# A change to a kernel

A Trainium2 kernel in raw Bass. Each change is traced through the code before it is run; then its result is given, and at the end why.

## The inputs

From the reference program:

~~~python
kernel_name = 'mk_vit_tower_cls_d1_tok_img768_r4_acf3f7'
~~~

The reference program's inputs, by name, type and shape:

~~~text
x: float32 [64, 3, 224, 224]
cls_tok: float32 [1, 1, 192]
L0_tok_ln_gamma: float32 [3840]
L0_tok_ln_beta: float32 [3840]
L0_tok_W: float32 [3840, 192]
L0_tok_b: float32 [192]
L0_attn_W_qkv: float32 [192, 576]
L0_attn_b_qkv: float32 [576]
L0_attn_W_out: float32 [192, 192]
L0_attn_b_out: float32 [192]
L0_ffn_switch_w: float32 [192, 8]
L0_ffn_switch_b: float32 [8]
L0_ffn_w1: float32 [8, 192, 768]
L0_ffn_b1: float32 [8, 768]
L0_ffn_w2: float32 [8, 768, 192]
L0_ffn_b2: float32 [8, 192]
~~~

## The kernel

This version passes the check below. Parts that the changes do not touch are left out, as marked.

~~~python
from contextlib import ExitStack
import concourse.bass as bass
from concourse import mybir
F32, F16, U32 = mybir.dt.float32, mybir.dt.float16, mybir.dt.uint32
ALU, ACT, AX = mybir.AluOpType, mybir.ActivationFunctionType, mybir.AxisListType
P = 128
IMAGES, SIDE, PATCH, CH = 64, 14, 16, 3
PATCHES = SIDE * SIDE
TOK = PATCHES + 1
REST = PATCHES - P
D, HEADS, HD = 192, 12, 16
TERMS = PATCH * PATCH * CH * 5
# ... lines 13 to 15 left out
EXPERTS, FF = 8, 768
NTOK = IMAGES * TOK
CAP = int(1.25 * NTOK / EXPERTS)
REC = 196
EPS = 1e-5
SCALE = 64.0
NF = D + EXPERTS
W_SW, W_V = 2 * D, 2 * D + EXPERTS
NW = 3 * D + EXPERTS
REST2 = REST + 2
FAR = float(1 << 22)
PT = 2 * P
PAIRS = (NTOK + EXPERTS * (PT - 1)) // PT
REGION = (NTOK // P + 3) * P
DUMMY = EXPERTS * REGION
CHUNK = NTOK // 16
FT = FF // P
# ... lines 33 to 35 left out
K_BLOCK, K_BEFORE, K_UPTO, K_IOTA, K_IOTA256, K_SEL, K_TAIL = 0, 128, 256, 384, 512, 640, 648
K_FIRST, K_UPPER, K_REGION, K_EXPERT, K_PAD, K_POWER, K_BOUND, K_SCALE, N_CONST3 = 656, 657, 658, 659, 660, 661, 666, 671, 672
def after(*steps):
    done, total = {}, 0
    for s in steps:
        name, n = s if isinstance(s, tuple) else (s, 1)
        total += n
        done[name] = total
    return done
PLAN = after("bits", ("again", 2), "onef", ("pe_e", 2), "b1_lo", "n_cnt", "power1", "n_e", "ntile", "dn", "power2", "end", "tails", "start", "sel_a", "vrow", "sel", ("vals", 2), "power3", "power4", "flags",
             ("rows", 2),
             "g_cnt", "tie", "tied", "room", "lim", "cut_cnt", "lo_prob", "val_lo", "cut", "vals_all", "tables")
SUMS = after("n", "end", "tail", "rows", "powers", "g", "before", "cut", "table")
# ... lines 49 to 51 left out
def starts(s):
    return isinstance(s, int) and s < 0
# ... lines 54 to 60 left out
def wait(eng, sem, value):
    if not (isinstance(value, int) and value <= 0):
        eng.wait_ge(sem, value)
def build(nc, xt, wraw, graw, braw, tokb, cls, wqkv, bqkv, wout, bout, wsw, bsw, w1, b1, w2, b2, consts, consts3, out):
    ctx = ExitStack()
    with ctx:
        sb = lambda name, shape, dt=F32: area.enter_context(nc.sbuf_tensor(name, shape, dt))
        area = ctx
        S = Sems(nc, ctx)
# ... lines 70 to 75 left out
        rec = sb("rec", [P, 2, 2, REC])
# ... lines 77 to 79 left out
        c3 = sb("c3", [P, N_CONST3])
        b1c = sb("b1c", [P, EXPERTS * FF // P])
        ps = ctx.enter_context(nc.psum_tensor("ps", [P, 8, 512], F32))
# ... lines 83 to 141 left out
        records = nc.dram_tensor("records", (DUMMY + PT, REC), F32).ap()
        bflat = nc.dram_tensor("bflat", (2, EXPERTS * FF), F16).ap()
        half6 = ps[:, 6, :].bitcast(F16).rearrange("p (s c) -> p s c", c=256)
        half7 = ps[:, 7, :].bitcast(F16).rearrange("p (s c) -> p s c", c=256)
        full7 = ps[:, 7, :].rearrange("p (s c) -> p s c", c=256)
        early.close()
        area = ctx
        onef = sb("onef", [P, P])
        cols = {n: sb(n, [P, 1]) for n in ("cnt", "n_e", "ntile", "end", "start", "vrow", "lo", "stepc", "cand", "below", "room", "lim", "cutc", "prob")}
        dn = sb("dn", [P, EXPERTS])
        powers = sb("powers", [P, POWERS])
# ... lines 153 to 158 stand in the diff
        rowt = sb("rowt", [P, PAIRS], U32)
        expt = sb("expt", [P, PAIRS], U32)
        tct = sb("tct", [P, 2, PAIRS])
        f1 = sb("f1", [P, 2, 2, FF])
        b1s = sb("b1s", [P, 2, EXPERTS * FF // P], F16)
        f2 = sb("f2", [P, 2, FT, D])
        fb2 = sb("fb2", [P, EXPERTS, D])
        w1s = sb("w1s", [P, EXPERTS, 4 * FF], F16)
        w2s = sb("w2s", [P, EXPERTS, FT * 2 * D], F16)
        xn4 = sb("xn4", [P, 4, 2, D])
        st4 = sb("st4", [P, 2, 2, 2, 256], F16)
        xt4 = sb("xt4", [P, 2, 4, PT], F16)
        hf = sb("hf", [P, 2, FT * PT])
        hh = sb("hh", [P, 2, FT * PT], F16)
        hl = sb("hl", [P, 2, FT * PT], F16)
        small = sb("small", [P, 2, 12])
        keepp = sb("keepp", [P, 4, 2, 2])
        xr = sb("xr", [P, 8, 2, REC])
        area = counting = ctx.enter_context(ExitStack())
        pe_e = sb("pe_e", [P, CHUNK])
        scr = sb("scr", [P, CHUNK])
        tied = sb("tied", [P, CHUNK])
# ... lines 181 to 197 left out
        def images_of(s):
            n = [s - k for k in range(5)]
            return n, [not isinstance(x, int) or 0 <= x < IMAGES for x in n]
        def filling(s):
            return isinstance(s, int) and s <= 4
        def embeds(s):
            return not isinstance(s, int) or s + 1 < IMAGES
        def upto(n):
            return min(n, IMAGES) if isinstance(n, int) else n
        @block.sync
        def _(sp):
# ... lines 209 to 218 left out
            sp.dma_start(brow0[:, :], tokb.partition_broadcast(P)).then_inc(S["tb_in"], 16)
# ... lines 220 to 237 left out
            sp.dma_start(bsb[:, :], bsw.rearrange("(a n) -> a n", a=1).partition_broadcast(P)).then_inc(S["wf_in"], 16)
            sp.dma_start(cst[:, C_COS:C_MULT], consts[:, C_COS:C_MULT]).then_inc(S["cs_in"], 16)
            sp.dma_start(c3[:, :], consts3).then_inc(S["c3_in"], 16)
            sp.dma_start(b1c[:, :], b1.rearrange("e (a n) -> (e a) n", a=16)).then_inc(S["c3_in"], 16)
            def image_in(s, p, half):
                (a, b, m, c, d), (on_a, on_b, on_m, on_c, on_d) = images_of(s)
                if embeds(s) and not starts(s):
# ... lines 245 to 249 left out
                    sp.dma_start(xb[:, 1 - p, :, 0:PATCHES], xt[bass.ds(s + 1, 1), :, :, :].rearrange("g p k t -> (g p) k t")).then_inc(S[f"x_in{1 - p}"], 16)
                if on_a:
                    sp.wait_ge(S["ho"], 2 * (a + 1))
                    carried(sp)
                    sp.dma_start(hp[bass.ds(PATCHES * a, P), :], hx[:, p, 0, :]).then_inc(S[f"hp_out{p}"], 16)
                    sp.dma_start(hp[bass.ds(PATCHES * a + P, REST), :], hx[0:REST, p, 1, :]).then_inc(S[f"hp_out{p}"], 16)
                if on_c:
# ... lines 257 to 260 left out
                    sp.dma_start(hr[:, 1 - p, 0, :], hp[bass.ds(PATCHES * c, P), :]).then_inc(S[f"hr_in{1 - p}"], 16)
                    sp.dma_start(hr[0:REST, 1 - p, 1, :], hp[bass.ds(PATCHES * c + P, REST), :]).then_inc(S[f"hr_in{1 - p}"], 16)
            run_images(sp, image_in)
        @block.gpsimd
        def _(pool):
# ... lines 266 to 279 left out
            def step(s, p, half):
                (a, b, m, c, d), (on_a, on_b, on_m, on_c, on_d) = images_of(s)
                def pixels_low():
                    if embeds(s):
# ... lines 284 to 286 left out
                        pool.tensor_tensor(xs[:, 1, at, 0:PATCHES], xb[:, 1 - p, at, 0:PATCHES], xs[:, 0, at, 0:PATCHES], ALU.subtract).then_inc(S["xs_lo1"], 1)
                def pixels():
                    if embeds(s):
# ... lines 290 to 292 left out
                        pool.tensor_tensor(part(0), part(0), part(KT // 2), ALU.add).then_inc(S["sqh"], 1)
                        pool.wait_ge(S["sqh"], 2 * s + 3)
                        pool.tensor_tensor(xsq[:, 0:2, 0:PATCHES], xsq[:, 0:2, 0:PATCHES], xsq[:, 2:4, 0:PATCHES], ALU.add).then_inc(S["sqh"], 1)
                        pool.wait_ge(S["sqh"], 2 * s + 4)
                        pool.tensor_tensor(xss[:, 0:PATCHES], xsq[:, 0, 0:PATCHES], xsq[:, 1, 0:PATCHES], ALU.add).then_inc(S["sqs"], 1)
# ... lines 298 to 306 left out
                def numbers():
                    if on_d:
                        wait(pool, S[f"sc_done{p}"], 32 * (half - 2))
                        carried(pool)
                        pool.tensor_copy(rec[:, p, :, REC - 1].bitcast(U32), tokn[:, :]).then_inc(S["tok"], 1)
                        pool.wait_ge(S["tok"], 2 * d + 1)
                        carried(pool)
                        pool.tensor_scalar(tokn[:, :], tokn[:, :], float(TOK), None, ALU.add).then_inc(S["tok"], 1)
                def rstd_2():
                    if on_d:
                        pool.wait_ge(S["ln2_mv"], 2 * (d + 1))
                        carried(pool)
                        pool.tensor_scalar(mve[:, 1, :], mv[:, 1, :, 1], EPS, None, ALU.add).then_inc(S["ln2_var"], 1)
# ... lines 320 to 570 left out
        def _(pe):
# ... lines 572 to 574 left out
            def bias(k):
                pe.wait_ge(S[f"w_in{k}"], 16)
                for n in range(SHIFTS):
                    rows = KP if n == 0 else FULL
                    last = pe.matmul(ps[:, 4, 0:D], gb[0:rows, 1, k, n:n + 1].broadcast_to([rows, P]), wr[0:rows, k, n, :],
# ... lines 580 to 591 left out
            def weights():
                pe.wait_ge(S["ws_in"], 16 * 13)
                for k in range(2):
                    o, at = ps[:, k, 0:NW // 2], slice(NW // 2 * k, NW // 2 * (k + 1))
                    pe.matmul(o, ones[:, :], wstage[:, 0, at], start=True, stop=False)
                    pe.matmul(o, ones[0:64, :], wstage[0:64, 1, at], start=False, stop=True).then_inc(S["prep_ps"], 1)
                pe.wait_ge(S["wf_in"], 16 * 4)
                pe.wait_ge(S["c_in"], 32)
                for i, n in enumerate((P, 65)):
                    pe.transpose(ps[:, 2, i * P:i * P + n], wf32[0:n, i, 0:P], ident[0:n, 0:n])
                    pe.transpose(ps[0:64, 3, i * P:i * P + n], wf32[0:n, i, P:D], ident[0:n, 0:n]).then_inc(S["prep_ps"], 1)
                pe.wait_ge(S["prep"], PREP["wot"])
                for i, n in enumerate((P, 65)):
                    o = ps[0:n, 2, 256 + i * EXPERTS:256 + (i + 1) * EXPERTS]
                    pe.matmul(o, wot[:, 0, i * P:i * P + n], wstage[:, 0, W_SW:W_V], start=True, stop=False)
                    pe.matmul(o, wot[0:64, 1, i * P:i * P + n], wstage[0:64, 1, W_SW:W_V], start=False, stop=True).then_inc(S["prep_ps"], 1)
                pe.wait_ge(S["mem"], 1)
                pe.wait_ge(S["prep"], PREP["wfold"])
            def turn_full(x, end):
                for t, n in enumerate((P, REST2)):
                    pe.transpose(full7[:, 0, t * P:t * P + n], x[0:n, t, 0:P], ident[0:n, 0:n])
                    last = pe.transpose(full7[0:end - P, 1, t * P:t * P + n], x[0:n, t, P:end], ident[0:n, 0:n])
                return last
            def stacked(o, q, t, c, n):
                for i, (a, w) in enumerate(((0, 0), (0, 1), (1, 0), (2, 2), (3, 3))):
                    last = pe.matmul(o, t1[:, q, a, t * P:(t + 1) * P], wst[:, w, c:c + n], start=(i == 0), stop=(i == 4))
                return last
            def pairs(q, w, u, half):
                for i in range(3):
                    h = HEADS * w + 2 * (3 * u + i)
                    for t, n in enumerate((P, REST2)):
                        last = pe.transpose(half[:, i, t * P:t * P + n], qks[0:n, q, t, h:h + 2, :, :].rearrange("p h s r -> p (h s r)"), idh[0:n, 0:n])
                return last
            def step(s, p, half):
                (a, b, m, c, d), (on_a, on_b, on_m, on_c, on_d) = images_of(s)
                def embed(i):
                    if embeds(s):
# ... lines 629 to 636 left out
                        for k in range(KT // 2 * half_k, KT // 2 * (half_k + 1)):
                            for j, (a, w) in enumerate(((0, 0), (0, 1), (1, 0))):
                                last = pe.matmul(ps[:, 6, t * 256:t * 256 + D + 1], xs[:, a, k, t * P:(t + 1) * P], wfs[:, w, k, :],
# ... lines 640 to 655 left out
                def scores_t(u):
                    if on_c:
                        pe.wait_ge(S["q2_cp"], 2 * c + (1 if u < 3 else 2))
                        wait(pe, S["exp"], 6 * c + u)
                        for kt in range(2):
                            for i in range(2):
                                r = slice(64 * i, 64 * i + 64)
                                last = pe.matmul(ps[:, 2 + i, kt * TOK:(kt + 1) * TOK], kms[r, 1 - p, u, kt * P:(kt + 1) * P], q2t[r, u, 0:TOK],
                                                 start=True, stop=True)
                        last.then_inc(S["st_ps"], 1)
                def weighted(g):
                    if on_c:
# ... lines 668 to 673 left out
                        for kt in range(2):
                            n = P if kt == 0 else TOK - P
                            for i in range(4):
                                last = pe.matmul(ps[32 * i:32 * i + 32, 5, 0:TOK], va[0:n, 1 - p, kt, 4 * g + i, :], pt[0:n, kt, 4 * g + i, :],
                                                 start=(kt == 0), stop=(kt == 1), tile_position=(0, 32 * i))
                        last.then_inc(S["ctx_ps"], 1)
                def context(u):
                    if on_c:
# ... lines 682 to 684 left out
                        for g in range(3):
                            last = pe.transpose(ps[:, 5, g * P:(g + 1) * P], ctxt[:, g, u * P:(u + 1) * P], ident)
# ... lines 687 to 691 left out
                def context_out():
                    if on_c:
                        pe.wait_ge(S["t2_cp"], c + 1)
                        pe.wait_ge(S["cn"], 2 * (c + 1))
                        for t in range(2):
                            o = ps[:, 5, t * NF:(t + 1) * NF]
                            pe.matmul(o, t2[:, 0, t * P:(t + 1) * P], wf32[:, 0, :], start=True, stop=False)
                            last = pe.matmul(o, t2[0:65, 1, t * P:(t + 1) * P], wf32[0:65, 1, :], start=False, stop=True)
                        last.then_inc(S["wo_ps"], 1)
                def values():
                    if on_m:
# ... lines 703 to 705 left out
                        for t in range(2):
                            last = stacked(ps[:, 4, t * NF:(t + 1) * NF], p, t, W_SW, NF)
# ... lines 708 to 726 left out
                def maxima(u):
                    if on_m:
                        pe.wait_ge(S["q_cp"], 2 * m + (1 if u < 3 else 2))
                        wait(pe, S["s_max"], 6 * m + u)
                        for q in range(2):
                            for i in range(2):
                                r = slice(64 * i, 64 * i + 64)
                                last = pe.matmul(ps[:, i, q * TOK:(q + 1) * TOK], qt[r, u, q * P:(q + 1) * P], kms[r, p, u, 0:TOK], start=True, stop=True)
# ... lines 735 to 745 left out
                def arrive():
                    if on_a:
# ... lines 748 to 750 left out
                        for t, n in enumerate((P, REST2)):
                            for c, src in enumerate((s1[0:n, t, 0, 0:P], s1[0:n, t, 1, 0:P], s1[0:n, t, 1, P:256], s1[0:n, t, 0, P:256])):
                                last = pe.transpose(half6[:, c, t * P:t * P + n], src, idh[0:n, 0:n])
                        last.then_inc(S["t1_ps"], 1)
                def prefix():
                    if on_d:
# ... lines 757 to 761 left out
                        for t in range(2):
                            o = ps[:, 4, 256 + t * EXPERTS:256 + (t + 1) * EXPERTS]
                            pe.matmul(o, trih[:, :], oh[:, p, t, :], start=True, stop=False)
                            last = pe.matmul(o, oneh[:, :], cum[:, p, t, :], start=False, stop=True)
# ... lines 766 to 840 left out
        def _(dve):
# ... lines 842 to 881 left out
            def weights():
                for n in range(2):
                    at = slice(NW // 2 * n, NW // 2 * (n + 1))
                    dve.wait_ge(S["prep_ps"], PREP_PS["wsum"] - 1 + n)
                    for k in range(2):
                        dve.scalar_tensor_tensor(out=wstage[:, k, at], in0=ps[:, n, 0:NW // 2], scalar=-1.0 / D, in1=wstage[:, k, at], op0=ALU.mult,
                                                 op1=ALU.add).then_inc(S["prep"], 1)
                dve.wait_ge(S["prep_ps"], PREP_PS["wo_turn"])
                dve.tensor_copy(wot[:, 0, :], ps[:, 2, 0:D + 1]).then_inc(S["prep"], 1)
                dve.tensor_copy(wot[0:64, 1, :], ps[0:64, 3, 0:D + 1]).then_inc(S["prep"], 1)
                dve.wait_ge(S["prep"], PREP["wcent"])
                dve.wait_ge(S["wst_hi"], 3)
                dve.tensor_tensor(wst[:, 1, :], wstage[:, 0, :], wst[:, 0, :], ALU.subtract).then_inc(S["prep"], 1)
                dve.tensor_tensor(wst[0:64, 3, :], wstage[0:64, 1, :], wst[0:64, 2, :], ALU.subtract).then_inc(S["prep"], 1)
                dve.tensor_tensor(wst[96:P, 3, :], wstage[96:P, 2, :], wst[96:P, 3, :], ALU.subtract).then_inc(S["prep"], 1)
                for i, n in enumerate((P, 65)):
                    dve.wait_ge(S["prep_ps"], PREP_PS["wo_sw"])
                    dve.tensor_copy(wf32[0:n, i, D:NF], ps[0:n, 2, 256 + i * EXPERTS:256 + (i + 1) * EXPERTS]).then_inc(S["prep"], 1)
                dve.wait_ge(S["wf_in"], 16 * 4)
                dve.wait_ge(S["cs_in"], 16)
                dve.wait_ge(S["prep"], PREP["wfold"])
            class Norm:
                def __init__(self, x, i, n, name):
                    self.x, self.i, self.n, self.name = x, i, n, name
                def sums(self):
# ... lines 907 to 913 left out
            def step(s, p, half):
# ... lines 915 to 979 left out
                def sums(u):
# ... lines 981 to 992 left out
                def route(n):
# ... lines 994 to 998 left out
                    elif n == 1:
                        dve.wait_ge(S["route"], 12 * d + 1)
                        wait(dve, S["le"], d)
                        dve.tensor_tensor(ld[:, :, :], lg, wide(lmx[:, :]), ALU.subtract).then_inc(S["route"], 1)
# ... lines 1003 to 1016 left out
                    elif n == 6:
                        dve.wait_ge(S["le"], d + 1)
                        dve.tensor_reduce(lmx[:, :], le[:, :, :], AX.X, ALU.add).then_inc(S["route"], 1)
# ... lines 1020 to 1022 left out
                    elif n == 8:
                        dve.wait_ge(S["prefix"], d + 1)
                        dve.tensor_tensor(sl[:, :, :], ps[:, 4, 256:256 + 2 * EXPERTS].rearrange("p (t e) -> p t e", t=2),
                                          cst[:, C_SLOT:C_SLOT + EXPERTS].unsqueeze(1).broadcast_to([P, 2, EXPERTS]), ALU.add).then_inc(S["route"], 1)
# ... lines 1027 to 1029 left out
                    elif n == 10:
                        dve.wait_ge(S["route"], 12 * d + 10)
                        dve.tensor_reduce(slot[:, :], sl2[:, :, :], AX.X, ALU.add).then_inc(S["route"], 1)
                    elif n == 11:
                        dve.wait_ge(S["route"], 12 * d + 11)
                        dve.tensor_tensor(idx[:, p, :], slot[:, :], cst[:, C_FAR:C_FAR + 2], ALU.add).then_inc(S["route"], 1)
                def sums1():
                    if on_a:
                        dve.wait_ge(S["ho"], 2 * (a + 1))
                        norm1.sums()
# ... lines 1040 to 1042 left out
                def scaled_low():
                    if on_a:
                        wait(dve, S["t1_ps"], a)
                        for t in range(2):
                            dve.wait_ge(S["s1_hi"], 3 * a + 1 + t)
                            dve.scalar_tensor_tensor(out=s1[:, t, 1, 0:D], in0=hx[:, p, t, :], scalar=rstd1[:, t:t + 1], in1=s1[:, t, 0, 0:D],
                                                     op0=ALU.mult, op1=ALU.subtract).then_inc(S["s1_lo"], 1)
                def added():
                    if on_d:
# ... lines 1052 to 1055 left out
                        dve.tensor_tensor(rec[:, p, :, 0:D], two[:, :, 0:D], hr[:, p, :, :], ALU.add).then_inc(S["h2"], 1)
                        dve.wait_ge(S["near"], 2 * (d + 1))
                        wait(dve, S["lgm"], d)
                        dve.tensor_tensor(lga[:, :, :], two[:, :, D:NF], near[:, p, :, :], ALU.add).then_inc(S["lga"], 1)
                def sums2():
                    if on_d:
                        dve.wait_ge(S["h2"], d + 1)
                        wait(dve, S["rec_m"], d)
                        norm2.sums()
# ... lines 1065 to 1067 left out
                if filling(s):
# ... lines 1069 to 1093 left out
                    sums(0)
# ... lines 1095 to 1097 left out
                    sums(1)
# ... lines 1099 to 1109 left out
                else:
# ... lines 1111 to 1129 left out
                    sums(0)
# ... lines 1131 to 1135 left out
                    sums(1)
# ... lines 1137 to 1151 left out
            run_images(dve, step, weights)
# ... lines 1153 to 1155 left out
        def run_tiles(eng, step):
            for s in range(8):
                step(s, s % 2, s, 0)
            whole = (PAIRS - 8) // 8
            with eng.Fori(0, whole) as i:
                for r in range(8):
                    step(8 * i + (8 + r), r % 2, r, i + 1)
            for s in range(8 + 8 * whole, PAIRS + 4):
                step(s, s % 2, s % 8, s // 8)
        def within(s, back):
            return not isinstance(s, int) or 0 <= s - back < PAIRS
        @block.sync
        def _(sp):
# ... lines 1169 to 1179 stand in the diff
            sp.wait_ge(S["plan"], PLAN["b1_lo"])
            sp.dma_start(bflat.rearrange("s (p n) -> p s n", p=P), b1s[:, :, :]).then_inc(S["b1_out"], 16)
            sp.wait_ge(S["b1_out"], 16)
            sp.wait_ge(S["f_zero"], 2)
# ... lines 1184 to 1201 stand in the diff
                sp.wait_ge(S[f"y_out{r}"], 32 * len(range(r, PAIRS, 8)))
        @block.gpsimd
        def _(pool):
            early_done(pool)
            pool.memset(padrec[:, :], 0.0).then_inc(S["f_zero"], 1)
            pool.wait_ge(S["f_zero"], 1)
            pool.memset(w1s[64:P, :, 3 * FF:4 * FF], 0.0).then_inc(S["f_zero"], 1)
            pool.wait_ge(S["f_zero"], 2)
            pool.memset(st4[:, :, :, :, :], 0.0).then_inc(S["st4_zero"], 1)
            pool.wait_ge(S["st4_zero"], 1)
            pool.memset(st4[:, :, :, 0, D:256:32].rearrange("p a t c -> p (a t) c"), 1.0).then_inc(S["st4"], 1)
            pool.wait_ge(S["c3_in"], 32)
            pool.tensor_copy(padrec[:, REC - 1:REC].bitcast(U32), c3[:, K_PAD:K_PAD + 1]).then_inc(S["padrec"], 1)
            def lows(e):
                q = e % 2
                pool.wait_ge(S["f_hi"], 3 * (e + 1))
                hi1, hi2 = w1s[:, e, :], w2s[:, e, :].rearrange("p (f s d) -> p f s d", f=FT, s=2)
                pool.tensor_tensor(hi1[:, FF:2 * FF], f1[:, q, 0, :], hi1[:, 0:FF], ALU.subtract).then_inc(S["f_lo"], 1)
                pool.wait_ge(S["f_lo"], 3 * e + 1)
                pool.tensor_tensor(hi1[0:64, 3 * FF:4 * FF], f1[0:64, q, 1, :], hi1[0:64, 2 * FF:3 * FF], ALU.subtract).then_inc(S["f_lo"], 1)
# ... lines 1222 to 1227 stand in the diff
            def step(s, p, r, q):
                if within(s, 3):
                    o = (r + 5) % 8
                    two = lambda i: small[:, p, 2 * i:2 * i + 2]
                    prob, number = xr[:, o, :, D + 2], xr[:, o, :, REC - 1].bitcast(U32)
                    threshold, last = small[:, p, 0:1], small[:, p, 1:2]
                    pool.wait_ge(S[f"x4_in{o}"], 16 * (q + 1 if r >= 3 else q))
                    carried(pool)
                    pool.tensor_copy(two(0), tct[:, :, bass.ds(s - 3, 1)].rearrange("p a n -> p (a n)")).then_inc(S["kept"], 1)
# ... lines 1237 to 1239 left out
                    pool.tensor_scalar(two(2), prob, threshold, None, ALU.is_equal).then_inc(S["kept"], 1)
                    pool.tensor_scalar(two(3), two(1), last, None, ALU.is_le).then_inc(S["kept"], 1)
                    pool.tensor_scalar(two(4), prob, threshold, None, ALU.is_gt).then_inc(S["kept"], 1)
# ... lines 1243 to 1245 left out
                    pool.tensor_tensor(two(1), two(4), two(5), ALU.add).then_inc(S["kept"], 1)
                    pool.wait_ge(S["kept"], 9 * (s - 3) + 7)
                    wait(pool, S["fin"], 2 * (s - 6))
                    pool.tensor_tensor(keepp[:, (r + 1) % 4, 0, :], two(1), prob, ALU.mult).then_inc(S["kept"], 1)
                    pool.wait_ge(S["kept"], 9 * (s - 3) + 8)
                    pool.tensor_tensor(keepp[:, (r + 1) % 4, 1, :], prob, keepp[:, (r + 1) % 4, 0, :], ALU.subtract).then_inc(S["kept"], 1)
                if within(s, 4):
# ... lines 1253 to 1255 left out
                    for t in range(2):
                        pool.indirect_dma_start(out, bass.IndirectOffsetOnAxis(ap=xr[:, o, t, REC - 1:REC].bitcast(U32), axis=0), orow[:, p, t, :],
                                                None, bounds_check=NTOK - 1, oob_is_err=False).then_inc(S[f"y_out{o}"], 16)
            run_tiles(pool, step)
        @block.scalar
        def _(act):
            act.drain().then_inc(S["early"], 1)
            early_done(act)
            for h in range(2):
# ... lines 1265 to 1270 stand in the diff
                if e == 2:
                    for a in range(2):
                        act.wait_ge(S[f"sc_done{a}"], 16 * IMAGES)
                    act.wait_ge(S["padrec"], 1)
# ... lines 1275 to 1287 stand in the diff
                    act.wait_ge(S["h_ps"], 3 * (s - 2) + 1 + i)
                    wait(act, S["hl"], 3 * (s - 3))
                    act.activation(hf[:, p, 2 * PT * i:2 * PT * (i + 1)], ps[:, 1 + 3 * p + i, :], ACT.Gelu).then_inc(S["hf"], 1)
                def high(i):
                    act.wait_ge(S["hf"], 3 * (s - 2) + 1 + i)
                    wait(act, S["y_ps"], s - 3)
                    act.activation(hh[:, p, 2 * PT * i:2 * PT * (i + 1)], hf[:, p, 2 * PT * i:2 * PT * (i + 1)], ACT.Copy).then_inc(S["hh"], 1)
                if within(s, 2):
                    gelu(0)
                    high(0)
                if within(s, 0):
                    act.wait_ge(S["xn4"], 2 * (s + 1))
                    wait(act, S["t4_ps"], s - 1)
                    act.activation(st4[:, p, :, 0, 0:D], xn4[:, r % 4, :, :], ACT.Copy).then_inc(S["x_hi"], 1)
                    act.activation(st4[:, p, :, 1, D:256], xn4[:, r % 4, :, P:D], ACT.Copy).then_inc(S["x_hi"], 1)
                if within(s, 2):
                    gelu(1)
                    high(1)
                if within(s, 1):
# ... lines 1307 to 1309 left out
                if within(s, 2):
# ... lines 1311 to 1314 left out
        def _(pe):
# ... lines 1316 to 1318 left out
            pe.wait_ge(S["plan"], PLAN["again"])
# ... lines 1320 to 1326 left out
            total = lambda o, w, x, name: pe.matmul(o, w, x, start=True, stop=True).then_inc(S[name], 1)
            block_sum = c3[:, K_BLOCK:K_BLOCK + P]
            pe.wait_ge(S["plan"], PLAN["n_cnt"])
            total(ps[:, 3, 0:1], block_sum, powers[:, 0:1], "sums")
            pe.wait_ge(S["plan"], PLAN["ntile"])
            total(ps[:, 3, 1:2], c3[:, K_UPTO:K_UPTO + P], cols["ntile"][:, :], "sums")
            pe.wait_ge(S["plan"], PLAN["onef"])
            pe.wait_ge(S["plan"], PLAN["dn"])
            total(ps[:, 4, 0:EXPERTS], onef[:, :], dn[:, :], "sums")
            pe.wait_ge(S["plan"], PLAN["vals"])
            total(ps[:, 5, 0:2 * PAIRS], onef[:, :], vals[:, 0:2, :].rearrange("p a n -> p (a n)"), "sums")
            pe.wait_ge(S["plan"], PLAN["power4"])
            total(ps[:, 4, 9:9 + POWERS], block_sum, powers[:, :], "sums")
            for n in range(STEPS):
# ... lines 1341 to 1351 stand in the diff
                pe.wait_ge(S["x_hi"], 2 * s)
                wait(pe, S["xt4"], s - 1)
                o = ps[:, 0, :].bitcast(F16).rearrange("p (c n) -> p c n", c=4)
                for t in range(2):
                    a = st4[:, 1 - p, t, :, :]
                    for c, src in enumerate((a[:, 0, 0:P], a[:, 1, 0:P], a[:, 1, P:256], a[:, 0, P:256])):
# ... lines 1358 to 1365 stand in the diff
            pe.wait_ge(S["b1_back"], 32)
            def step(s, p, r, q):
                load = lambda n: pe.value_load(expt[0:1, bass.ds(n, 1)], min_val=0, max_val=EXPERTS - 1)
                expert["before"] = load(s - 3) if r == 0 and within(s, 3) else expert.get("last")
# ... lines 1370 to 1376 stand in the diff
                        for i, (a, w) in enumerate(((0, 0), (0, 1), (1, 0), (2, 2), (3, 3))):
                            last = pe.matmul(ps[:, 1 + 3 * p + f // 2, (f % 2) * PT:(f % 2 + 1) * PT],
                                             w1s[:, bass.ds(e, 1), w * FF + f * P:w * FF + (f + 1) * P], xt4[:, p, a, :],
# ... lines 1380 to 1385 stand in the diff
                    pe.wait_ge(S["hl"], 3 * (s - 2))
                    wait(pe, S["fin"], 2 * (s - 3))
                    for t in range(2):
                        y = ps[:, 7, t * D:(t + 1) * D]
                        for f in range(FT):
                            at = f * PT + t * P
                            for i, (a, w) in enumerate(((hh, 0), (hh, 1), (hl, 0))):
# ... lines 1393 to 1398 stand in the diff
            dve.wait_ge(S["pall"], 2 * IMAGES)
            dve.tensor_scalar(bits[:, :, :], pall[:, 1, :, :], float(4 << 23), float(127 << 23), ALU.mult, ALU.add).then_inc(S["plan"], 1)
            dve.wait_ge(S["plan"], PLAN["bits"])
            for t in range(2):
                spread = lambda a: a.rearrange("p (c i) -> p i c", i=4).unsqueeze(2).broadcast_to([P, 4, EXPERTS, 16])
                dve.tensor_tensor(again[:, t, :, :].rearrange("p i (e c) -> p i e c", e=EXPERTS), spread(pall[:, 0, t, :]),
                                  spread(bits[:, t, :].bitcast(F32)), ALU.mult).then_inc(S["plan"], 1)
            dve.drain().then_inc(S["early"], 1)
            early_done(dve)
            dve.memset(onef[:, :], 1.0).then_inc(S["plan"], 1)
            C = {n: c[:, :] for n, c in cols.items()}
            took = ps[:, 6, 0:1]
            def normed(s, p, r, q):
                x = xr[:, r, :, :]
                dve.wait_ge(S[f"x4_in{r}"], 16 * (q + 1))
                wait(dve, S["x_hi"], 2 * (s - 3))
                wait(dve, S["x_lo"], s - 3)
                for t in range(2):
                    dve.tensor_scalar(xn4[:, r % 4, t, :], x[:, t, 0:D], x[:, t, D:D + 1], x[:, t, D + 1:D + 2], ALU.subtract, ALU.mult).then_inc(S["xn4"], 1)
            def remainder(s, p, r=None):
                r = s if r is None else r
                dve.wait_ge(S["x_hi"], 2 * s + 1)
                dve.wait_ge(S["xn4"], 2 * (s + 1))
                wait(dve, S["t4_ps"], s - 1)
                dve.tensor_tensor(st4[:, p, :, 1, 0:D], xn4[:, r % 4, :, :], st4[:, p, :, 0, 0:D], ALU.subtract).then_inc(S["x_lo"], 1)
            first = c3[:, K_FIRST:K_FIRST + 1]
            iota, iota256 = c3[:, K_IOTA:K_IOTA + P], c3[:, K_IOTA256:K_IOTA256 + P]
            dve.wait_ge(S["c3_in"], 32)
            for h in range(2):
                at = slice(2 * TOK * h, 2 * TOK * (h + 1))
                dve.wait_ge(S["pt_ps"], 2 + 2 * h)
                dve.wait_ge(S["prob"], h + 1)
                dve.scalar_tensor_tensor(out=pe_e[:, at], in0=ps[:, h, 0:2 * TOK], scalar=c3[:, K_UPPER:K_UPPER + 1], in1=tied[:, at],
                                         op0=ALU.is_le, op1=ALU.mult).then_inc(S["plan"], 1)
            dve.wait_ge(S["prob"], 3)
            dve.tensor_tensor(b1s[:, 1, :], b1c[:, :], b1s[:, 0, :], ALU.subtract).then_inc(S["plan"], 1)
            dve.wait_ge(S["plan"], PLAN["pe_e"])
            def count(src, bound, op, acc, name, n=CHUNK):
                dve.tensor_scalar(scr[:, 0:n], src, bound, None, op, ALU.add, accum_out=C[acc]).then_inc(S[name], 1)
            def power(j, scratch_read):
                dve.wait_ge(S["plan"], PLAN[scratch_read])
                dve.tensor_scalar(scr[:, :], pe_e[:, :], c3[:, K_BOUND + j:K_BOUND + j + 1], None, ALU.is_ge, ALU.add, accum_out=powers[:, j:j + 1]).then_inc(S["plan"], 1)
            power(0, "pe_e")
            power(1, "n_cnt")
            dve.wait_ge(S["sums"], SUMS["n"])
            dve.tensor_copy(C["n_e"], ps[:, 3, 0:1]).then_inc(S["plan"], 1)
            dve.wait_ge(S["plan"], PLAN["n_e"])
            dve.wait_ge(S["plan"], PLAN["n_cnt"])
            count(iota256, C["n_e"], ALU.is_lt, "ntile", "plan", P)
            dve.tensor_scalar(dn[:, :], c3[:, K_SEL:K_SEL + EXPERTS], C["n_e"], None, ALU.mult).then_inc(S["plan"], 1)
            power(2, "ntile")
            dve.wait_ge(S["sums"], SUMS["end"])
            dve.wait_ge(S["plan"], PLAN["ntile"])
            dve.tensor_copy(C["end"], ps[:, 3, 1:2]).then_inc(S["plan"], 1)
            dve.wait_ge(S["sums"], SUMS["tail"])
            dve.tensor_tensor(tails[:, :], ps[:, 4, 0:EXPERTS], c3[:, K_TAIL:K_TAIL + EXPERTS], ALU.add).then_inc(S["plan"], 1)
            dve.wait_ge(S["plan"], PLAN["end"])
            dve.tensor_tensor(C["start"], C["end"], C["ntile"], ALU.subtract).then_inc(S["plan"], 1)
            dve.wait_ge(S["plan"], PLAN["start"])
            dve.tensor_scalar(ended[:, :], iota, C["end"], first, ALU.is_lt, ALU.mult).then_inc(S["plan"], 1)
            dve.scalar_tensor_tensor(out=C["vrow"], in0=C["start"], scalar=-float(PT), in1=c3[:, K_REGION:K_REGION + 1],
                                     op0=ALU.mult, op1=ALU.add).then_inc(S["plan"], 1)
            dve.wait_ge(S["plan"], PLAN["sel_a"])
            dve.scalar_tensor_tensor(out=sel[:, :], in0=iota, scalar=C["start"], in1=ended[:, :], op0=ALU.is_ge, op1=ALU.mult).then_inc(S["plan"], 1)
            dve.wait_ge(S["plan"], PLAN["sel"])
            dve.wait_ge(S["plan"], PLAN["vrow"])
            dve.scalar_tensor_tensor(out=vals[:, 0, :], in0=iota256[:, 0:PAIRS], scalar=C["vrow"], in1=sel[:, 0:PAIRS],
                                     op0=ALU.add, op1=ALU.mult).then_inc(S["plan"], 1)
            dve.tensor_scalar(vals[:, 1, :], sel[:, 0:PAIRS], c3[:, K_EXPERT:K_EXPERT + 1], None, ALU.mult).then_inc(S["plan"], 1)
            power(3, "power2")
            power(4, "power3")
            dve.wait_ge(S["sums"], SUMS["powers"])
            dve.scalar_tensor_tensor(out=flags[:, :], in0=ps[:, 4, 9:9 + POWERS], scalar=float(CAP), in1=c3[:, K_POWER:K_POWER + POWERS],
                                     op0=ALU.is_ge, op1=ALU.mult).then_inc(S["plan"], 1)
            dve.wait_ge(S["plan"], PLAN["flags"])
            dve.tensor_reduce(C["lo"], flags[:, :], AX.X, ALU.add).then_inc(S["lo"], 1)
            dve.wait_ge(S["lo"], 1)
            dve.tensor_scalar(C["cand"], C["lo"], 1.5, None, ALU.mult).then_inc(S["cand"], 1)
            dve.tensor_scalar(C["stepc"], C["lo"], 0.5, None, ALU.mult).then_inc(S["halved"], 1)
            dve.wait_ge(S["halved"], 1)
            table = ps[:, 5, 0:4 * PAIRS].rearrange("p (a n) -> p a n", a=4)
            for n in range(STEPS):
                dve.wait_ge(S["cand"], n + 1)
                count(pe_e[:, :], C["cand"], ALU.is_ge, "cnt", "count")
                dve.tensor_scalar(C["stepc"], C["stepc"], 0.5, None, ALU.mult).then_inc(S["halved"], 1)
                dve.wait_ge(S["halved"], 2 * n + 2)
                dve.wait_ge(S["lo"], n + 1)
                dve.tensor_scalar(C["below"], C["lo"], C["stepc"], None, ALU.add).then_inc(S["halved"], 1)
                if n == 1:
                    dve.wait_ge(S["sums"], SUMS["rows"])
                    dve.tensor_scalar(rowt[:, :], table[:, 0, :], float(DUMMY), None, ALU.add).then_inc(S["plan"], 1)
                    dve.tensor_copy(expt[:, :], table[:, 1, :]).then_inc(S["plan"], 1)
                dve.wait_ge(S["sum_ps"], n + 1)
                dve.scalar_tensor_tensor(out=took, in0=ps[:, 2, 0:1], scalar=float(CAP), in1=C["cand"], op0=ALU.is_ge, op1=ALU.mult).then_inc(S["took"], 1)
                dve.wait_ge(S["took"], n + 1)
                dve.wait_ge(S["halved"], 2 * n + 3)
                dve.scalar_tensor_tensor(out=C["cand"], in0=took, scalar=C["stepc"], in1=C["below"], op0=ALU.add, op1=ALU.max).then_inc(S["cand"], 1)
                dve.tensor_tensor(C["lo"], took, C["lo"], ALU.max).then_inc(S["lo"], 1)
# ... lines 1497 to 1531 stand in the diff
                    wait(dve, S["y_ps"], s - 3)
                    c = slice(2 * PT * i, 2 * PT * (i + 1))
                    dve.tensor_tensor(hl[:, p, c], hf[:, p, c], hh[:, p, c], ALU.subtract).then_inc(S["hl"], 1)
                ahead = isinstance(s, int) and s < 2
                if within(s, 4):
                    dve.wait_ge(S["based"], 4 * (s - 3))
                    dve.wait_ge(S["y_ps"], s - 3)
                    if not isinstance(s, int) or s >= 6:
                        dve.wait_ge(S[f"y_out{(r + 2) % 8}"], 32 * (q + 1 if r >= 6 else q))
                    for t in range(2):
                        dve.scalar_tensor_tensor(out=orow[:, p, t, :], in0=ps[:, 7, t * D:(t + 1) * D], scalar=keepp[:, r % 4, 0, t:t + 1],
                                                 in1=base[:, r % 4, t, :], op0=ALU.mult, op1=ALU.add).then_inc(S["fin"], 1)
                if within(s, 0) and not ahead:
                    normed(s, p, r, q)
                if within(s, 2):
                    low(0)
                    low(1)
                if within(s, 0) and not ahead:
# ... lines 1550 to 1555 stand in the diff
                    for t in range(2):
                        dve.scalar_tensor_tensor(out=base[:, (r + 1) % 4, t, :], in0=xn4[:, (r + 1) % 4, t, :], scalar=keepp[:, (r + 1) % 4, 1, t:t + 1], in1=x[:, t, 0:D],
                                                 op0=ALU.mult, op1=ALU.add).then_inc(S["based"], 1)
                    e = dve.value_load(expt[0:1, bass.ds(s - 3, 1)], min_val=0, max_val=EXPERTS - 1)
                    for t in range(2):
                        dve.wait_ge(S["based"], 4 * (s - 3) + 1 + t)
                        dve.scalar_tensor_tensor(out=base[:, (r + 1) % 4, t, :], in0=fb2[:, bass.ds(e, 1), :].rearrange("p e d -> p (e d)"),
                                                 scalar=keepp[:, (r + 1) % 4, 0, t:t + 1], in1=base[:, (r + 1) % 4, t, :],
                                                 op0=ALU.mult, op1=ALU.add).then_inc(S["based"], 1)
            run_tiles(dve, step)
def constants3():
# ... lines 1567 to 1571 left out
    c[:, K_BEFORE:K_BEFORE + P] = same & (k[:, None] < k[None])
    c[:, K_UPTO:K_UPTO + P] = (k[:, None] == 0) & (e[:, None] <= e[None])
    c[:, K_IOTA:K_IOTA + P] = np.arange(P)
    c[:, K_IOTA256:K_IOTA256 + P] = PT * np.arange(P)
# ... lines 1576 to 1579 left out
    c[:, K_SCALE] = 16.0 ** (e - EXPERTS)
    c[:, K_REGION] = e * REGION - DUMMY
# ... lines 1582 to 1588 left out
def kernel(x, cls_tok, L0_tok_ln_gamma, L0_tok_ln_beta, L0_tok_W, **others):
# ... lines 1590 to 1592 left out
    xt, wr, gr, br, mult = lay_out(np.asarray(x), np.asarray(L0_tok_ln_gamma), np.asarray(L0_tok_ln_beta), np.asarray(L0_tok_W))
# ... lines 1594 to 1597 left out
    given.update(c=constants(mult), c3=constants3())
# ... lines 1599 to 1616 left out
    rows, mult = [], np.zeros(KP, np.float32)
# ... lines 1618 to 1628 left out
    rows, mult = layout()
# ... lines 1630 to 1665 left out
~~~

## The check

Each version is built for the chip and then run in the instruction-level simulator with its race detector on. The run must end, and the outputs must be finite and agree with the reference within bounds. A version can fail by a data race, a semaphore race, a deadlock, NaN or inf, wrong values, a read of memory that it has not written, or a refusal by the build. The simulator fills memory that was never written with NaN and refuses most reads of bytes that still belong to an earlier tile.

## Change 1, to the kernel above

~~~diff
--- before.py
+++ after.py
@@ -153,6 +153,10 @@
         flags = sb("flags", [P, POWERS])
         tails = sb("tails", [P, EXPERTS], U32)
         padrec = sb("padrec", [P, REC])
+        padtwo = padrec[:, :].unsqueeze(1).broadcast_to([P, 2, REC])
+        warm = sb("warm", [P, 1])
+        late = ps[:, 7, 2 * D:512]
+        upto_cut = late[:, 2 * PAIRS:2 * PAIRS + 3]
         ended = sb("ended", [P, P])
         sel = sb("sel", [P, P])
         vals = sb("vals", [P, 4, PAIRS])
@@ -1169,11 +1173,13 @@
             early_done(sp)
             def weights(e):
                 q = e % 2
-                wait(sp, S["f_hi"], 3 * (e - 1))
-                wait(sp, S["f_lo"], 3 * (e - 1))
+                wait(sp, S["f_hi"], 3 * (e - 2) + 2)
+                wait(sp, S["f_lo"], 3 * (e - 2) + 2)
                 sp.dma_start(f1[:, q, 0, :], w1[e, 0:P, :]).then_inc(S[f"f_in{q}"], 16)
                 for r in (0, 64):
                     sp.dma_start(f1[r:r + 64, q, 1, :], w1[e, P:D, :]).then_inc(S[f"f_in{q}"], 16)
+                wait(sp, S["f_hi"], 3 * (e - 1))
+                wait(sp, S["f_lo"], 3 * (e - 1))
                 sp.dma_start(f2[:, q, :, :], w2[e].rearrange("(f p) d -> p f d", p=P)).then_inc(S[f"f_in{q}"], 16)
             weights(0)
             weights(1)
@@ -1184,18 +1190,20 @@
             for i, r in enumerate((64, 96)):
                 sp.dma_start(w1s[r:r + 1, :, 3 * FF:4 * FF], bflat[i:i + 1, :].rearrange("a (e n) -> a e n", e=EXPERTS)).then_inc(S["b1_back"], 16)
             sp.wait_ge(S["padrec"], 1)
-            for t in range(2):
-                sp.dma_start(records[DUMMY + t * P:DUMMY + (t + 1) * P, :], padrec[:, :]).then_inc(S["pad_out"], 16)
-            for e in range(2, EXPERTS):
+            sp.dma_start(records[DUMMY:DUMMY + PT, :].rearrange("(t p) c -> p t c", p=P), padtwo).then_inc(S["pad_out"], 16)
+            for e in range(2, EXPERTS - 2):
                 weights(e)
-            sp.dma_start(fb2[:, :, :].rearrange("p e d -> p (e d)"), b2.rearrange("e d -> (e d)").partition_broadcast(P)).then_inc(S["b2_in"], 16)
-            sp.wait_ge(S["tail_out"], 32 * EXPERTS)
-            sp.wait_ge(S["pad_out"], 32)
+            sp.wait_ge(S["tail_out"], 16 * EXPERTS)
+            sp.wait_ge(S["pad_out"], 16)
             sp.wait_ge(S["plan"], PLAN["rows"])
             def step(s, p, r, q):
                 if within(s, 0):
                     row = sp.value_load(rowt[0:1, bass.ds(s, 1)], min_val=0, max_val=DUMMY)
                     wait(sp, S[f"y_out{r}"], 32 * q)
+                    if isinstance(s, int) and s == 4:
+                        weights(EXPERTS - 2)
+                        weights(EXPERTS - 1)
+                        sp.dma_start(fb2[:, :, :].rearrange("p e d -> p (e d)"), b2.rearrange("e d -> (e d)").partition_broadcast(P)).then_inc(S["b2_in"], 16)
                     sp.dma_start(xr[:, r, :, :], records[bass.ds(row, PT), :].rearrange("(t p) c -> p t c", p=P)).then_inc(S[f"x4_in{r}"], 16)
             run_tiles(sp, step)
             for r in range(8):
@@ -1222,6 +1230,7 @@
                 pool.wait_ge(S["f_lo"], 3 * e + 2)
                 pool.tensor_tensor(hi2[:, :, 1, :], f2[:, q, :, :], hi2[:, :, 0, :], ALU.subtract).then_inc(S["f_lo"], 1)
             pool.wait_ge(S["padrec"], 1)
+            pool.wait_ge(S["plan"], PLAN["vals"])
             for e in range(EXPERTS):
                 lows(e)
             pool.wait_ge(S["plan"], PLAN["tables"])
@@ -1265,6 +1274,7 @@
                 act.wait_ge(S["pt_ps"], 2 * h + 2)
                 act.activation(tied[:, 2 * TOK * h:2 * TOK * (h + 1)], ps[:, h, 0:2 * TOK], ACT.Copy).then_inc(S["prob"], 1)
             act.wait_ge(S["c3_in"], 32)
+            act.wait_ge(S["plan"], PLAN["onef"])
             act.activation(b1s[:, 0, :], b1c[:, :], ACT.Copy).then_inc(S["prob"], 1)
             for e in range(EXPERTS):
                 q = e % 2
@@ -1275,13 +1285,13 @@
                     act.wait_ge(S["plan"], PLAN["tails"])
                     for n in range(EXPERTS):
                         end = act.value_load(tails[0:1, n:n + 1], min_val=0, max_val=DUMMY - PT)
-                        for t in range(2):
-                            act.dma_start(records[bass.ds(end + t * P, P), :], padrec[:, :]).then_inc(S["tail_out"], 16)
+                        act.dma_start(records[bass.ds(end, PT), :].rearrange("(t p) c -> p t c", p=P), padtwo).then_inc(S["tail_out"], 16)
                 act.wait_ge(S[f"f_in{q}"], 64 * (e // 2 + 1))
                 hi1, hi2 = w1s[:, e, :], w2s[:, e, :].rearrange("p (f s d) -> p f s d", f=FT, s=2)
                 act.activation(hi1[:, 0:FF], f1[:, q, 0, :], ACT.Copy).then_inc(S["f_hi"], 1)
                 act.activation(hi1[:, 2 * FF:3 * FF], f1[:, q, 1, :], ACT.Copy).then_inc(S["f_hi"], 1)
                 act.activation(hi2[:, :, 0, :], f2[:, q, :, :], ACT.Copy).then_inc(S["f_hi"], 1)
+            act.activation(warm[:, :], onef[:, 0:1], ACT.Gelu)
             act.wait_ge(S["st4"], 1)
             def step(s, p, r, q):
                 def gelu(i):
@@ -1341,11 +1351,7 @@
                 pe.wait_ge(S["count"], n + 1)
                 total(ps[:, 2, 0:1], block_sum, cols["cnt"][:, :], "sum_ps")
             pe.wait_ge(S["plan"], PLAN["g_cnt"])
-            total(ps[:, 3, 2:3], block_sum, cols["cnt"][:, :], "sums")
-            pe.wait_ge(S["plan"], PLAN["tied"])
-            total(ps[:, 4, 8:9], c3[:, K_BEFORE:K_BEFORE + P], tied[:, CHUNK - 1:CHUNK], "sums")
-            pe.wait_ge(S["plan"], PLAN["cut_cnt"])
-            total(ps[:, 3, 3:4], block_sum, cols["cutc"][:, :], "sums")
+            total(upto_cut[:, 0:1], block_sum, cols["cnt"][:, :], "sums")
             expert = {}
             def turned(s, p):
                 pe.wait_ge(S["x_lo"], s)
@@ -1358,8 +1364,6 @@
                         last = pe.transpose(o[:, c, t * P:(t + 1) * P], src, idh[:, :])
                 last.then_inc(S["t4_ps"], 1)
             turned(1, 1)
-            pe.wait_ge(S["plan"], PLAN["vals_all"])
-            total(ps[:, 5, 2 * PAIRS:4 * PAIRS], onef[:, :], vals[:, 2:4, :].rearrange("p a n -> p (a n)"), "sums")
             pe.wait_ge(S["plan"], PLAN["rows"])
             pe.wait_ge(S["f_hi"], 3 * EXPERTS)
             pe.wait_ge(S["f_lo"], 3 * EXPERTS)
@@ -1370,7 +1374,7 @@
                 if within(s, 1) and not (isinstance(s, int) and s == 1):
                     turned(s, p)
                 if within(s, 2):
-                    e = expert["last"] = load(s - 2)
+                    e = expert["last"] = expert["next"] if r != 0 and "next" in expert else load(s - 2)
                     pe.wait_ge(S["xt4"], s - 1)
                     wait(pe, S["hf"], 3 * (s - 3))
                     for f in range(FT):
@@ -1380,6 +1384,14 @@
                                              start=(i == 0), stop=(i == 4))
                         if f % 2 == 1:
                             last.then_inc(S["h_ps"], 1)
+                        if f == FT // 2 and r != 7 and within(s, 1):
+                            expert["next"] = load(s - 1)
+                if isinstance(s, int) and s == 2:
+                    pe.wait_ge(S["plan"], PLAN["tied"])
+                    total(upto_cut[:, 1:2], c3[:, K_BEFORE:K_BEFORE + P], tied[:, CHUNK - 1:CHUNK], "sums")
+                if isinstance(s, int) and s == 3:
+                    pe.wait_ge(S["plan"], PLAN["cut_cnt"])
+                    total(upto_cut[:, 2:3], block_sum, cols["cutc"][:, :], "sums")
                 if within(s, 3):
                     e = expert["before"]
                     pe.wait_ge(S["hh"], 3 * (s - 2))
@@ -1393,6 +1405,9 @@
                                 last = pe.matmul(y, a[:, 1 - p, at:at + P], w2s[:, bass.ds(e, 1), (2 * f + w) * D:(2 * f + w + 1) * D],
                                                  start=(f == 0 and i == 0), stop=(f == FT - 1 and i == 2))
                     last.then_inc(S["y_ps"], 1)
+                if isinstance(s, int) and s == 3:
+                    pe.wait_ge(S["plan"], PLAN["vals_all"])
+                    total(late[:, 0:2 * PAIRS], onef[:, :], vals[:, 2:4, :].rearrange("p a n -> p (a n)"), "sums")
             run_tiles(pe, step)
         @block.vector
         def _(dve):
@@ -1497,35 +1512,37 @@
             dve.wait_ge(S["lo"], STEPS + 1)
             dve.wait_ge(S["count"], STEPS)
             count(pe_e[:, :], C["lo"], ALU.is_gt, "cnt", "plan")
+            dve.wait_ge(S["st4"], 1)
+            normed(0, 0, 0, 0)
             dve.wait_ge(S["plan"], PLAN["g_cnt"])
             dve.tensor_scalar(scr[:, :], pe_e[:, :], C["lo"], None, ALU.is_equal).then_inc(S["plan"], 1)
+            remainder(0, 0)
+            normed(1, 1, 1, 0)
             dve.wait_ge(S["plan"], PLAN["tie"])
             dve.tensor_tensor_scan(tied[:, :], onef[:, 0:1].broadcast_to([P, CHUNK]), scr[:, :], 0.0, ALU.mult, ALU.add).then_inc(S["plan"], 1)
-            dve.wait_ge(S["st4"], 1)
-            normed(0, 0, 0, 0)
-            dve.wait_ge(S["sums"], SUMS["g"])
-            dve.tensor_scalar(C["room"], ps[:, 3, 2:3], -1.0, float(CAP), ALU.mult, ALU.add).then_inc(S["plan"], 1)
-            dve.wait_ge(S["sums"], SUMS["before"])
-            dve.wait_ge(S["plan"], PLAN["room"])
-            dve.tensor_tensor(C["lim"], C["room"], ps[:, 4, 8:9], ALU.subtract).then_inc(S["plan"], 1)
-            dve.wait_ge(S["plan"], PLAN["lim"])
-            dve.wait_ge(S["plan"], PLAN["tied"])
-            dve.wait_ge(S["plan"], PLAN["g_cnt"])
-            count(tied[:, :], C["lim"], ALU.is_lt, "cutc", "plan")
-            remainder(0, 0)
-            normed(1, 1, 1, 0)
-            dve.tensor_scalar(C["prob"], C["lo"], c3[:, K_SCALE:K_SCALE + 1], None, ALU.mult).then_inc(S["plan"], 1)
-            dve.wait_ge(S["plan"], PLAN["lo_prob"])
-            dve.tensor_scalar(vals[:, 2, :], sel[:, 0:PAIRS], C["prob"], None, ALU.mult).then_inc(S["plan"], 1)
-            dve.wait_ge(S["sums"], SUMS["cut"])
-            dve.wait_ge(S["plan"], PLAN["cut_cnt"])
-            dve.tensor_copy(C["cutc"], ps[:, 3, 3:4]).then_inc(S["plan"], 1)
-            dve.wait_ge(S["plan"], PLAN["cut"])
-            dve.tensor_scalar(vals[:, 3, :], sel[:, 0:PAIRS], C["cutc"], None, ALU.mult).then_inc(S["plan"], 1)
             remainder(1, 1)
-            dve.wait_ge(S["sums"], SUMS["table"])
-            dve.tensor_copy(tct[:, :, :], table[:, 2:4, :]).then_inc(S["plan"], 1)
-            dve.wait_ge(S["b2_in"], 16)
+            def cut_limit():
+                dve.wait_ge(S["sums"], SUMS["g"])
+                dve.tensor_scalar(C["room"], upto_cut[:, 0:1], -1.0, float(CAP), ALU.mult, ALU.add).then_inc(S["plan"], 1)
+                dve.wait_ge(S["sums"], SUMS["before"])
+                dve.wait_ge(S["plan"], PLAN["room"])
+                dve.tensor_tensor(C["lim"], C["room"], upto_cut[:, 1:2], ALU.subtract).then_inc(S["plan"], 1)
+                dve.wait_ge(S["plan"], PLAN["lim"])
+                dve.wait_ge(S["plan"], PLAN["tied"])
+                dve.wait_ge(S["plan"], PLAN["g_cnt"])
+                count(tied[:, :], C["lim"], ALU.is_lt, "cutc", "plan")
+                dve.tensor_scalar(C["prob"], C["lo"], c3[:, K_SCALE:K_SCALE + 1], None, ALU.mult).then_inc(S["plan"], 1)
+                dve.wait_ge(S["plan"], PLAN["lo_prob"])
+                dve.tensor_scalar(vals[:, 2, :], sel[:, 0:PAIRS], C["prob"], None, ALU.mult).then_inc(S["plan"], 1)
+            def cut_table():
+                dve.wait_ge(S["sums"], SUMS["cut"])
+                dve.wait_ge(S["plan"], PLAN["cut_cnt"])
+                dve.tensor_copy(C["cutc"], upto_cut[:, 2:3]).then_inc(S["plan"], 1)
+                dve.wait_ge(S["plan"], PLAN["cut"])
+                dve.tensor_scalar(vals[:, 3, :], sel[:, 0:PAIRS], C["cutc"], None, ALU.mult).then_inc(S["plan"], 1)
+                dve.wait_ge(S["sums"], SUMS["table"])
+                dve.tensor_copy(tct[:, :, :], late[:, 0:2 * PAIRS].rearrange("p (a n) -> p a n", a=2)).then_inc(S["plan"], 1)
+                dve.wait_ge(S["b2_in"], 16)
             def step(s, p, r, q):
                 def low(i):
                     dve.wait_ge(S["hh"], 3 * (s - 2) + 1 + i)
@@ -1550,6 +1567,10 @@
                     remainder(s, p, r)
                 if within(s, 2):
                     low(2)
+                if isinstance(s, int) and s == 2:
+                    cut_limit()
+                if isinstance(s, int) and s == 3:
+                    cut_table()
                 if within(s, 3):
                     x = xr[:, (r + 5) % 8, :, :]
                     dve.wait_ge(S["kept"], 9 * (s - 3) + 9)
~~~

### Trace

1. Hunks in order.
- Names: `padtwo` (view of padrec), `warm`, `late = ps[:, 7, 2 * D:512]`, `upto_cut` (three columns behind the table).
- SP `weights`: f1 loads gated on 3(e-2)+2, and f2 keeps 3(e-1).
- SP pad and tail DMAs merged, counts halved; experts 6 and 7 and fb2 move to s == 4.
- Pool: a wait on PLAN["vals"].
- ACT: a wait on "onef", one tail DMA per expert, a Gelu into `warm`.
- PE: g, before, cut and table sums go from banks 3, 4, 3, 5 to bank 7. Before, cut and table move into steps 2 and 3; the expert register load is prefetched.
- DVE: normed and remainder come earlier; `cut_limit` runs at step 2 and `cut_table` at step 3.

2. Sizes. NTOK = 64·197 = 12608, so PAIRS = (12608 + 2040)//256 = 57. `late` has 512 - 384 = 128 columns and the use is 2·57 + 3 = 117, so it fits. y takes columns 0:384, so no bytes are shared.

3. f1 gate. Can f1 of e be overwritten while still read? ACT's f1 copies are its first two per expert, and Pool's first two f_lo increments are the f1 subtractions. For e = 2 the gate is 2 on both, which covers both readers. Can f_in{q} mix rounds? f_hi ≥ 3(e-2)+2 means ACT has passed `64 * (e // 2 + 1)` for e-2, so that round has fully landed. Closed.

4. Does moving weights 6 and 7 to s == 4 stall? SP steps 0 to 3 need tail_out 128, pad_out 16 and PLAN["rows"]. ACT issues the eight tail DMAs at e == 2, and 8·16 = 128. PE's `f_hi` 24 then waits for SP at s == 4, whose waits need only f_hi and f_lo from earlier experts. DVE's `remainder(0, 0)` waits x_hi 1, from ACT step 0, after all experts. Pool's `lows` need PLAN["vals"], which DVE reached long before. No cycle there.

5. Counter order. DVE's plan increments run g_cnt, tie, tied, room, lim, cut_cnt, lo_prob, val_lo, cut, vals_all, tables: the PLAN list. PE's sums run g, before, cut, table: the SUMS list. The interleaved normed and remainder use other semaphores. Matching.

6. Step 3 as a cycle. PE: h of s = 3, wait cut_cnt (DVE step 2), cut sum, y (needs hh 3, hl 3, both from step 2), wait vals_all, table sum. DVE step 3: lows, then cut_table, which needs cut, then table. y needs nothing from DVE step 3, so the run does not hang.

7. Expert prefetch. s = 2 has no "next" and loads 0, then loads entry 1 at f == 3; s = 3 uses entry 1. r = 7 skips the prefetch and r = 0 loads afresh. s = 57 loads entry 56, used at s = 58. `before` is taken from "last" ahead of its update. The indices hold.

8. `warm` reads onef after ACT's wait on PLAN["onef"], and nothing reads warm. padtwo's repeat is on a DMA source, which the Trainium skill's DMA page allows.

9. has_written. Each sum is a single start/stop matmul and none falls inside an open y group, since PE issues them before or after the whole y block. A later start clears bits, not data. Values in columns 384 and up survive y.

10. Bank 7 and two engines. The Trainium skill's PSUM page says TensorE writing and VectorE reading one bank and quadrant together collide even at disjoint columns, so bytes being apart does not help. Does something order each DVE read against each PE write in bank 7?
- g sum, then `room`: ordered by SUMS["g"].
- before sum: PE waits only PLAN["tied"], which precedes room. DVE's `room` read of `upto_cut[:, 0:1]` waits only SUMS["g"]. Neither waits for the other. Formerly g sat in bank 3 and before in bank 4, so this pair shared no bank. Now it does. In time, DVE reaches room after low(2), which follows PE's last h of step 2 by two ACT passes, so actual overlap is unlikely; the order is still absent.

11. The cut read against y. PE at s == 3: `pe.wait_ge(S["plan"], PLAN["cut_cnt"])`, the sum into `upto_cut[:, 2:3]`, then with hh ≥ 3, hl ≥ 3 and a fin wait of 0, y into `ps[:, 7, t * D:(t + 1) * D]`: 2·6·3 = 36 matmuls of 192 columns, all 128 partitions, roughly 3 µs. DVE: `dve.wait_ge(S["sums"], SUMS["cut"])`, then `dve.tensor_copy(C["cutc"], upto_cut[:, 2:3])`. Does a DVE wait before it cover y? low(2) of step 3 needs hh 6, which rests on h of step 3, issued before y. No y_ps wait comes before DVE step 4. Does PE wait for PLAN["cut"] before y? It waits for "vals_all" only after y. So this read is free to fall inside the y writes.

12. Timing agrees. low(2) comes about two ACT passes and a subtraction of 512 columns after the last h, some 2 µs, inside y's 3 µs. If DVE is early instead, the cut semaphore releases it just as PE begins y. The old cut sum was in bank 3, read while y used bank 7.

13. Later bank 7 uses. The table sum follows y in PE order, and DVE's tct copy waits SUMS["table"]. y of s = 4 waits fin 2, which DVE raises in step 4 after that copy. Ordered.

14. Left-out lines: orow and base allocation and the xt4 producer are unseen.

15. Weighing. Plan order, counts, space in bank 7 and the step cycle hold. Two bank pairs are unordered: room against the before sum, possible, and the cutc read against y of step 3, near certain to overlap. The forecast is a PSUM bank conflict reported as a data race, with the remaining doubt on whether the detector judges by bank or only by bytes.

Verdict before the run: it fails with a data race (chance of passing: 22 in 100).

### Result

The version failed with a data race.

~~~text
PsumBankConflict: PSUM bank conflict (core 0): DVE READ(ps) and the earlier PE WRITE(ps) both use PSUM bank 7, partitions 0-31, and nothing orders them: the earlier instruction is PE instruction #13204 and engine DVE is only synchronized with PE instructions through #13203.
Prior Instruction I-8592 :  PE Matmult wait:S[plan]>=29 out=[dt.float32@ps_set+4083:[[4096, 128], [1, 1]]] in=[dt.float32@tied_set+787:[[788, 128], [1, 1]], dt.float32@c3_set+128:[[672, 128], [1, 128]]] start_tensor_calc=True stop_tensor_calc=True tile_size=(128, 128) tile_position=(0, 0)  update:S[sums]++1
Current Instruction I-14097 : DVE TensorScalarPtr wait:S[sums]>=6 out=[dt.float32@room_set:[[1, 128], [1, 1]]] in=[dt.float32@ps_set+4082:[[4096, 128], [1, 1]], -1, 1970] op0=AluOpType.mult reverse0=False op1=AluOpType.add reverse1=False apply_transpose=False is_tensor_scalar_addr=False is_scalar_tensor_tensor=False is_tensor_tensor_scan=False negate_second_output=False  update:S[plan]++1
~~~

## Trying a fix

Step 10 found this: PE's matmul waiting `S[plan]>=29` is the before sum (column 4083), and DVE's `room` read (column 4082) waits only `S[sums]>=6`. Raise that wait to 7. Step 11's `cutc` read needs PE to wait for `PLAN["cut"]` before y.

~~~diff
--- before.py
+++ after.py
@@ -1393,4 +1393,5 @@
                     pe.wait_ge(S["plan"], PLAN["cut_cnt"])
                     total(upto_cut[:, 2:3], block_sum, cols["cutc"][:, :], "sums")
+                    pe.wait_ge(S["plan"], PLAN["cut"])
                 if within(s, 3):
                     e = expert["before"]
@@ -1524,6 +1525,6 @@
             def cut_limit():
                 dve.wait_ge(S["sums"], SUMS["g"])
+                dve.wait_ge(S["sums"], SUMS["before"])
                 dve.tensor_scalar(C["room"], upto_cut[:, 0:1], -1.0, float(CAP), ALU.mult, ALU.add).then_inc(S["plan"], 1)
-                dve.wait_ge(S["sums"], SUMS["before"])
                 dve.wait_ge(S["plan"], PLAN["room"])
                 dve.tensor_tensor(C["lim"], C["room"], upto_cut[:, 1:2], ALU.subtract).then_inc(S["plan"], 1)
~~~

The before sum needs only `tied`, so waiting for it ahead of `room` closes no cycle. The cut sum then follows `lim` through `cut_cnt`. DVE reaches the `cutc` copy using h of step 3 and the cut sum, both issued before PE's new wait, so y cannot be locked out. Counts and space stay unchanged. The remaining risk is a fault in left-out lines or in the moved loads that the first stop hid. Chance of passing: 87 in 100.

The patched version passed the check.

The run confirms the two orders together; neither hunk was tested alone, and the patched version was not run on a chip. The patch cures both conflicts. It gives up some overlap: y of step 3 now waits for DVE's `cutc` copy, behind that step's `low(2)`. The cut sum could instead follow y, with y waiting for `PLAN["lim"]`. The forecast's "needs only `tied`" is false: PE also waits `xt4` and issues h first. No printed wait on that path needs `room`; the producer of `xt4` is in left-out lines, and the patched run shows no deadlock.

## Why change 1 failed

The deciding rule comes from the Trainium skill's PSUM page: two engines on one bank and quadrant collide even at disjoint columns, with error 1004 and wrong data. Before the change, g in bank 3 and before in bank 4 shared no bank, and the cut sum was read before the first y. A chip is exposed whenever the accesses overlap in time; how often is not run.

The trace in hindsight. Step 10 decided it: it named the exact pair, wait and old banks. One sentence is false: step 12 says that the old cut sum was read while y used bank 7. The old `cutc` read stood in DVE's code ahead of `run_tiles(dve, step)`, and the first y needs `hl` 3 from DVE's step 2, so no y had begun; the verdict does not rest on it. The sizes recount: 57 pairs, 117 of 128 columns, 36 matmuls.

Step 15 ranked the cut read against y above the reported pair; "near certain to overlap" rests on the time estimates of step 12, a guess that is not run. The checker asks for an order, and DVE meets the `room` pair first, in step 2. That DVE was synchronized just short of the before sum likely reflects the `low(2)` chain that step 10 described.

The second pair, the `cutc` read against y, is ordered in the patched version, but no run reported it. The doubt whether the detector goes by bank or by bytes is settled: by bank.

To carry over. When small PSUM results that had separate banks are packed into one bank, recheck every access by another engine against every TensorE write to that bank that shares a quadrant with it, whatever the columns; a wait for the producer of the value read does not order the next write.
